# First full kernel: self-attention block, windowed attention recurrence and top-2 expert FFN, pipelined over five engines with hand-placed semaphores

A Trainium2 kernel in raw Bass, reviewed for correctness before it was run.

## The reference

~~~python
import numpy as np
import jax
import jax.numpy as jnp
def _softmax(x, axis=-1):
    return jax.nn.softmax(x, axis=axis)
def _gelu(x):
    return jax.nn.gelu(x, approximate=True)
def _silu(x):
    return jax.nn.silu(x)
def _sigmoid(x):
    return jax.nn.sigmoid(x)
def _layernorm(x, axis=-1, eps=1e-05):
    m = jnp.mean(x, axis=axis, keepdims=True)
    v = jnp.var(x, axis=axis, keepdims=True)
    return (x - m) / jnp.sqrt(v + eps)
def _scatter_add(tgt, idx, src, axis=0):
    return tgt.at[idx].add(src)
def _segment_sum(src, seg, n):
    return jax.ops.segment_sum(src, seg, n)
kernel_name = 'mk_conv_attn_hybrid_d2_conv_nhwc512_r4_12e8d4'
def setup_inputs(seed: int=0):
    np.random.seed(seed)
    _w = jnp.asarray
    def _rec_inputs():
        import jax
        import jax.numpy as jnp
        _gk = jax.random.key(seed)
        x = -0.0003929 + 0.9999 * jax.random.normal(jax.random.fold_in(_gk, 1), (8, 16, 16, 128), jnp.float32)
        return x
    x = _rec_inputs()
    def _L0_conv_setup():
        import jax, jax.numpy as jnp
        import numpy as np
        B, H, W, C = (8, 16, 16, 128)
        D = C // 8
        key = jax.random.key(seed)
        ks = jax.random.split(key, 5)
        scale = 1.0 / np.sqrt(C)
        return {'x': jax.random.normal(ks[0], (B, H, W, C), dtype=jnp.float32), 'Wf': jax.random.normal(ks[1], (C, D), dtype=jnp.float32) * scale, 'bf': jnp.zeros((D,), dtype=jnp.float32), 'Wg': jax.random.normal(ks[2], (C, D), dtype=jnp.float32) * scale, 'bg': jnp.zeros((D,), dtype=jnp.float32), 'Wh': jax.random.normal(ks[3], (C, D), dtype=jnp.float32) * scale, 'bh': jnp.zeros((D,), dtype=jnp.float32), 'Wv': jax.random.normal(ks[4], (D, C), dtype=jnp.float32) * (1.0 / np.sqrt(D)), 'bv': jnp.zeros((C,), dtype=jnp.float32), 'gamma': jnp.float32(0.01)}
    _L0_conv_all = _L0_conv_setup()
    _L0_conv_in = {k: v for k, v in _L0_conv_all.items() if k in ('Wf', 'bf', 'Wg', 'bg', 'Wh', 'bh', 'Wv', 'bv', 'gamma')}
    del _L0_conv_all
    def _L1_attn_setup():
        import jax, jax.numpy as jnp
        from jax import lax
        import numpy as np
        N_STEPS = 5
        key = jax.random.key(seed)
        kH, kv, k1, k2, k3 = jax.random.split(key, 5)
        B, S, D = (32, 128, 128)
        scale = 1.0 / np.sqrt(D)
        return {'H': jax.random.normal(kH, (B, S, D), dtype=jnp.float32), 'v': jax.random.normal(kv, (D, 1), dtype=jnp.float32) * scale, 'W1': jax.random.normal(k1, (D, D), dtype=jnp.float32) * scale, 'W2': jax.random.normal(k2, (D, D), dtype=jnp.float32) * scale, 'W3': jax.random.normal(k3, (D, D), dtype=jnp.float32) * scale}
    _L1_attn_all = _L1_attn_setup()
    _L1_attn_in = {k: v for k, v in _L1_attn_all.items() if k in ('v', 'W1', 'W2', 'W3')}
    del _L1_attn_all
    def _L1_ffn_setup():
        import jax, jax.numpy as jnp
        import numpy as np
        B, S, D, H, E = (4, 512, 128, 256, 8)
        key = jax.random.key(seed)
        ks = jax.random.split(key, 4)
        x = jax.random.normal(ks[0], (B, S, D), jnp.float32)
        Wr = jax.random.normal(ks[1], (E, D), jnp.float32) * 0.02
        br = jnp.zeros((E,), jnp.float32)
        W1 = jax.random.normal(ks[2], (E, D, H), jnp.float32) * 0.02
        b1 = jnp.zeros((E, H), jnp.float32)
        W2 = jax.random.normal(ks[3], (E, H, D), jnp.float32) * 0.02
        b2 = jnp.zeros((E, D), jnp.float32)
        return {'x': x, 'Wr': Wr, 'br': br, 'W1': W1, 'b1': b1, 'W2': W2, 'b2': b2}
    _L1_ffn_all = _L1_ffn_setup()
    _L1_ffn_in = {k: v for k, v in _L1_ffn_all.items() if k in ('Wr', 'br', 'W1', 'b1', 'W2', 'b2')}
    del _L1_ffn_all
    return {'x': x, 'L0_conv_Wf': _L0_conv_in['Wf'], 'L0_conv_bf': _L0_conv_in['bf'], 'L0_conv_Wg': _L0_conv_in['Wg'], 'L0_conv_bg': _L0_conv_in['bg'], 'L0_conv_Wh': _L0_conv_in['Wh'], 'L0_conv_bh': _L0_conv_in['bh'], 'L0_conv_Wv': _L0_conv_in['Wv'], 'L0_conv_bv': _L0_conv_in['bv'], 'L0_conv_gamma': _L0_conv_in['gamma'], 'L1_attn_v': _L1_attn_in['v'], 'L1_attn_W1': _L1_attn_in['W1'], 'L1_attn_W2': _L1_attn_in['W2'], 'L1_attn_W3': _L1_attn_in['W3'], 'L1_ffn_Wr': _L1_ffn_in['Wr'], 'L1_ffn_br': _L1_ffn_in['br'], 'L1_ffn_W1': _L1_ffn_in['W1'], 'L1_ffn_b1': _L1_ffn_in['b1'], 'L1_ffn_W2': _L1_ffn_in['W2'], 'L1_ffn_b2': _L1_ffn_in['b2']}
def reference(x, L0_conv_Wf, L0_conv_bf, L0_conv_Wg, L0_conv_bg, L0_conv_Wh, L0_conv_bh, L0_conv_Wv, L0_conv_bv, L0_conv_gamma, L1_attn_v, L1_attn_W1, L1_attn_W2, L1_attn_W3, L1_ffn_Wr, L1_ffn_br, L1_ffn_W1, L1_ffn_b1, L1_ffn_W2, L1_ffn_b2):
    import jax
    import jax.numpy as jnp
    def _L0_conv_ref(x, Wf, bf, Wg, bg, Wh, bh, Wv, bv, gamma):
        import jax, jax.numpy as jnp
        import numpy as np
        B, H, W, C = (8, 16, 16, 128)
        D = C // 8
        b, h, w, c = x.shape
        n = h * w
        xf = x.reshape(b, n, c)
        f = xf @ Wf + bf
        g = xf @ Wg + bg
        hh = xf @ Wh + bh
        s = jnp.einsum('bnd,bmd->bnm', f, g)
        attn = jax.nn.softmax(s, axis=-1)
        context = jnp.einsum('bnm,bmd->bnd', attn, hh)
        o = gamma * context @ Wv + bv + xf
        return o.reshape(b, h, w, c)
    def _L1_attn_ref(H, v, W1, W2, W3):
        import jax, jax.numpy as jnp
        from jax import lax
        import numpy as np
        N_STEPS = 5
        B, S, D = H.shape
        def step(carry, ht):
            H_prev, H_prev_tilde = carry
            temp = jnp.tanh(H_prev @ W1 + (ht @ W2)[:, None, :] + H_prev_tilde @ W3)
            w_t = jax.nn.softmax(temp @ v, axis=1)
            ht_hat = jnp.sum(H_prev_tilde * w_t, axis=1)
            ht_tilde = ht + jax.nn.relu(ht_hat)
            H_prev = jnp.concatenate([H_prev[:, 1:, :], ht[:, None, :]], axis=1)
            H_prev_tilde = jnp.concatenate([H_prev_tilde[:, 1:, :], ht_tilde[:, None, :]], axis=1)
            return ((H_prev, H_prev_tilde), ht_tilde)
        init = (jnp.zeros((B, N_STEPS, D), H.dtype), jnp.zeros((B, N_STEPS, D), H.dtype))
        _, ys = lax.scan(step, init, jnp.swapaxes(H, 0, 1))
        return jnp.swapaxes(ys, 0, 1)
    def _L1_ffn_ref(x, Wr, br, W1, b1, W2, b2):
        import jax, jax.numpy as jnp
        import numpy as np
        B, S, D, H, E = (4, 512, 128, 256, 8)
        b, s, d = x.shape
        n = b * s
        e = Wr.shape[0]
        xf = x.reshape(n, d)
        logits = xf @ Wr.T + br
        probs = jax.nn.softmax(logits, axis=-1)
        top2_prob, top2_idx = jax.lax.top_k(probs, 2)
        comb = jnp.zeros((n, e), x.dtype).at[jnp.arange(n)[:, None], top2_idx].add(top2_prob)
        h = jax.nn.gelu(jnp.einsum('nd,edh->enh', xf, W1) + b1[:, None, :], approximate=False)
        o = jnp.einsum('enh,ehd->end', h, W2) + b2[:, None, :]
        y = jnp.einsum('ne,end->nd', comb, o)
        return y.reshape(b, s, d)
    def _gn(v, G=32, eps=1e-05):
        B_, H_, W_, C_ = v.shape
        g = v.reshape(B_, H_, W_, G, C_ // G)
        m = jnp.mean(g, axis=(1, 2, 4), keepdims=True)
        s = jnp.var(g, axis=(1, 2, 4), keepdims=True)
        return ((g - m) / jnp.sqrt(s + eps)).reshape(v.shape)
    def _ln_c(v, eps=1e-06):
        m = jnp.mean(v, axis=-1, keepdims=True)
        s = jnp.var(v, axis=-1, keepdims=True)
        return (v - m) / jnp.sqrt(s + eps)
    def _ln_t(v, eps=1e-05):
        m = jnp.mean(v, axis=-1, keepdims=True)
        s = jnp.var(v, axis=-1, keepdims=True)
        return (v - m) / jnp.sqrt(s + eps)
    def _to_tokens(v):
        B_, H_, W_, C_ = v.shape
        return v.reshape(B_, H_ * W_, C_)
    def _from_tokens(t, like):
        return t.reshape(like.shape)
    x = _L0_conv_ref(x, L0_conv_Wf, L0_conv_bf, L0_conv_Wg, L0_conv_bg, L0_conv_Wh, L0_conv_bh, L0_conv_Wv, L0_conv_bv, L0_conv_gamma)
    t = _to_tokens(x)
    t = t + _L1_attn_ref(_ln_t(t), L1_attn_v, L1_attn_W1, L1_attn_W2, L1_attn_W3)
    t = t + _L1_ffn_ref(_ln_t(t), L1_ffn_Wr, L1_ffn_br, L1_ffn_W1, L1_ffn_b1, L1_ffn_W2, L1_ffn_b2)
    x = _from_tokens(t, x)
    return x
_drawn_inputs = setup_inputs
def setup_inputs(seed=0):
    import zlib
    import numpy as np
    out = dict(_drawn_inputs(seed))
    spreads = {'L0_conv_bf': (0.0, 0.8),
     'L0_conv_bg': (0.0, 0.8),
     'L0_conv_bh': (0.0, 0.8),
     'L0_conv_bv': (0.0, 0.1),
     'L1_ffn_br': (0.0, 0.8),
     'L1_ffn_b1': (0.0, 0.8),
     'L1_ffn_b2': (0.0, 0.8)}
    factors = {'L0_conv_Wf': 8.0,
     'L0_conv_Wg': 8.0,
     'L0_conv_Wh': 8.0,
     'L0_conv_Wv': 6.057,
     'L1_ffn_Wr': 8.0,
     'L1_ffn_W1': 8.0,
     'L1_ffn_W2': 8.0}
    for name, (base, spread) in spreads.items():
        noise = np.random.default_rng([zlib.crc32(name.encode()), seed]).standard_normal(out[name].shape)
        drawn = base * np.exp(spread * noise) if base else spread * noise
        out[name] = jnp.asarray(drawn.astype(out[name].dtype))
    for name, factor in factors.items():
        out[name] = (out[name] * factor).astype(out[name].dtype)
    return out
~~~

## The kernel

A first version; none has passed the check yet.

The kernel computes the whole reference in one launch. A prologue runs the per-image self-attention over eight images and leaves the residual stream transposed in `t1T` and the normalised input of the recurrence in `hT`. The 256-step recurrence then runs as a tight chain over PE, ACT and DVE with two-deep buffers. The expert FFN of each finished 16-step tile is spread over the following two tiles, so that its router, up, GELU, down and accumulate work fills the gaps of the chain.

~~~python
from contextlib import ExitStack
import numpy as np
import concourse.bass as bass
from concourse import mybir
F32 = mybir.dt.float32
I32 = mybir.dt.int32
U32 = mybir.dt.uint32
ALU = mybir.AluOpType
ACT = mybir.ActivationFunctionType
AX_X = mybir.AxisListType.X
P = 128
B = 8
S = 256
D = 128
DH = 16
WIN = 5
OLD = WIN - 1
HALF = S // P
TS = 16
TILES = S // TS
E = 8
HID = 256
HH = HID // P
UNITS = E * HH
LEAD = 5
ACC_LAG = 9
W5 = WIN * B
W4 = OLD * B
HCOLS = (S + WIN) * B
STG = (TS + WIN) * B
EPS = 1e-5
NODES = 64
NODE_H = (np.log(22.0) - np.log(1e-8)) / (NODES - 1)
def node_constants():
    a = np.exp(np.log(1e-8) + NODE_H * np.arange(NODES)).astype(np.float32)
    h = np.float32(NODE_H)
    return a, h, float(np.sum(float(h) * np.tanh(a.astype(np.float64))))
def shape_constants():
    a, h, _ = node_constants()
    c = np.zeros((P, 2 * P + 1 + E + W4), np.float32)
    c[:, 0:P] = np.eye(P)
    c[0:NODES, P:2 * P] = h
    c[NODES, P:2 * P] = 1.0
    c[0:NODES, 2 * P] = a / 2
    c[:, 2 * P + 1:2 * P + 1 + E] = np.arange(E)
    for j in range(OLD):
        c[:, 2 * P + 1 + E + j * B:2 * P + 1 + E + (j + 1) * B] = -np.log(OLD - j)
    return c
def build(nc, x, Wf, bf, Wg, bg, Wh, bh, Wv, bv, gamma, v, W1, W2, W3, Wr, br, F1, b1, F2, b2, consts, out):
    K0 = node_constants()[2]
    x_tok_dram = x.rearrange("b h w c -> b (h w) c").rearrange("b (u p) c -> p (b u) c", p=P)
    out_dram = out.rearrange("b h w c -> b (h w) c")
    with ExitStack() as ctx:
        def sb(name, shape, dt=F32):
            return ctx.enter_context(nc.sbuf_tensor(name, shape, dt))
        def pair(name, shape, dt=F32):
            return [sb(f"{name}{i}", shape, dt) for i in range(2)]
        def sem(name):
            return ctx.enter_context(nc.semaphore(name))
        bank = [ctx.enter_context(nc.psum_tensor(f"bank{i}", [P, 512], F32)) for i in range(8)]
        cst = sb("cst", [P, 2 * P + 1 + E + W4])
        ident = cst[:, 0:P]
        fold_w = cst[:, P:2 * P]
        half_nodes = cst[0:NODES, 2 * P:2 * P + 1]
        iota8 = cst[:, 2 * P + 1:2 * P + 1 + E]
        g_init = cst[:, 2 * P + 1 + E:]
        w1 = sb("w1", [P, D])
        w2 = sb("w2", [P, D])
        w3 = sb("w3", [P, D])
        w3h = sb("w3h", [P, D])
        vcol = sb("vcol", [P, 1])
        vrep = sb("vrep", [P, P])
        nvrep = sb("nvrep", [P, P])
        wfg = sb("wfg", [P, 48])
        wh = sb("wh", [P, DH])
        bfg = sb("bfg", [48, 1])
        bhc = sb("bhc", [DH, 1])
        gam = sb("gam", [DH, 1])
        wv = sb("wv", [DH, P])
        bvc = sb("bvc", [P, 1])
        wr_rows = sb("wr_rows", [E, D])
        wrT = sb("wrT", [P, E])
        brb = sb("brb", [P, E])
        f1 = sb("f1", [P, E, HID])
        f2 = sb("f2", [P, UNITS, D])
        b1_rows = sb("b1_rows", [UNITS, P])
        b1T = sb("b1T", [P, UNITS])
        b2s = sb("b2s", [E, D])
        neghalf = sb("neghalf", [P, HALF])
        x_tok = sb("x_tok", [P, B * HALF, D])
        xT = sb("xT", [P, B, S])
        fT = sb("fT", [DH, B, S])
        gT = sb("gT", [DH, B, S])
        hh = sb("hh", [P, B * HALF, DH])
        nmax = pair("nmax", [P, HALF])
        esum = pair("esum", [P, HALF])
        rsum = pair("rsum", [P, HALF])
        prob = pair("prob", [P, HALF, S])
        probT = pair("probT", [P, HALF, S])
        ctxT = pair("ctxT", [DH, S])
        t1T = sb("t1T", [P, S, B])
        bst = pair("bst", [P, HALF, 6])
        bmv = pair("bmv", [P, HALF, 2])
        bve = pair("bve", [P, HALF])
        brs = pair("brs", [P, HALF])
        bnm = pair("bnm", [P, HALF])
        hn = pair("hn", [P, HALF, D])
        hT = sb("hT", [P, S + WIN, B])
        hst = pair("hst", [P, STG])
        T = pair("T", [P, W5])
        th = pair("th", [P, W5])
        GF = pair("GF", [P, W4])
        Z = pair("Z", [NODES, W4])
        Dy = pair("Dy", [P, W5])
        X = pair("X", [P, W5])
        Cm = pair("Cm", [P, W5])
        Q = pair("Q", [P, B])
        hM = pair("hM", [P, B])
        ybuf = pair("ybuf", [P, TS, B])
        t2T = sb("t2T", [P, B, TS])
        acc = pair("acc", [P, D])
        mst = sb("mst", [P, 6])
        mmv = sb("mmv", [P, 2])
        mve = sb("mve", [P, 1])
        mrs = sb("mrs", [P, 1])
        xn = sb("xn", [P, D])
        xnT = pair("xnT", [P, P])
        lg = sb("lg", [P, E])
        top = sb("top", [P, 8])
        topi = sb("topi", [P, 8], U32)
        topf = sb("topf", [P, 8])
        mask0 = sb("mask0", [P, E])
        mask = sb("mask", [P, E])
        dl = sb("dl", [P, E])
        ul = sb("ul", [P, E])
        rl = sb("rl", [P, E])
        r2 = sb("r2", [P, E])
        el = sb("el", [P, E])
        es = sb("es", [P, 1])
        ers = sb("ers", [P, 1])
        comb = pair("comb", [P, E])
        combT = sb("combT", [E, P])
        hid = pair("hid", [P, P])
        psA = bank[0:2]
        psS = bank[2:4]
        psH = bank[4]
        psO = bank[5:7]
        psT = bank[7]
        ld_cst, ld_x, ld_w, ld_attn, ld_ffn = (sem(n) for n in ("ld_cst", "ld_x", "ld_w", "ld_attn", "ld_ffn"))
        prep = sem("prep")
        pads = sem("pads")
        xt_ps, xt_sb, fg_ps, fg_sb, hh_ps, hh_sb = (sem(n) for n in ("xt_ps", "xt_sb", "fg_ps", "fg_sb", "hh_ps", "hh_sb"))
        wt_ps, wt_sb = sem("wt_ps"), sem("wt_sb")
        sc_ps, mx_done, exp_done, rs_done, pn_done = (sem(n) for n in ("sc_ps", "mx_done", "exp_done", "rs_done", "pn_done"))
        pt_ps, pt_sb, cx_ps, cx_sb, o_ps, t1_done = (sem(n) for n in ("pt_ps", "pt_sb", "cx_ps", "cx_sb", "o_ps", "t1_done"))
        tk_ps, bst_done, bmv_done, bve_done, brs_done, bnm_done = (
            sem(n) for n in ("tk_ps", "bst_done", "bmv_done", "bve_done", "brs_done", "bnm_done"))
        hn_done, ht_ps, ht_done = sem("hn_done"), sem("ht_ps"), sem("ht_done")
        hst_loaded = sem("hst_loaded")
        projected = sem("projected")
        temp_ready = sem("temp_ready")
        score_ready = sem("score_ready")
        th_ready = sem("th_ready")
        x8_ready = sem("x8_ready")
        z_ready = sem("z_ready")
        q_ready = sem("q_ready")
        g_ready = sem("g_ready")
        f_ready = sem("f_ready")
        x_ready = sem("x_ready")
        y_ready = sem("y_ready")
        c_ready = sem("c_ready")
        dy_ready = sem("dy_ready")
        hm_ready = sem("hm_ready")
        t2_done, tok_ps, copied, stats, aggr, ve_done, rstd_done, xn_done, xn_ps, xnT_done, lg_ps = (
            sem(n) for n in ("t2_done", "tok_ps", "copied", "stats", "aggr", "ve_done", "rstd_done", "xn_done",
                             "xn_ps", "xnT_done", "lg_ps"))
        lg_done, top_done, topi_done, topf_done, m0_done, mask_done, dl_done, ul_done, rl_done, r2_done, el_done = (
            sem(n) for n in ("lg_done", "top_done", "topi_done", "topf_done", "m0_done", "mask_done", "dl_done",
                             "ul_done", "rl_done", "r2_done", "el_done"))
        es_done, ers_done, comb_done, ct_ps, ct_done, b2_ps, b2_done = (
            sem(n) for n in ("es_done", "ers_done", "comb_done", "ct_ps", "ct_done", "b2_ps", "b2_done"))
        up_ps, gelu_done = sem("up_ps"), sem("gelu_done")
        down_ps, acc_done = sem("down_ps"), sem("acc_done")
        stored = sem("stored")
        N_ATTN, N_FFN = 7, 5
        block = ctx.enter_context(nc.Block())
        def bc(ap, n=WIN):
            return ap.unsqueeze(1).to_broadcast([P, n, B])
        def in5(ap):
            return ap.rearrange("p (w b) -> p w b", b=B)
        def over_tiles(eng, tile):
            for k in range(2):
                tile(k, TS * k, TS, True)
            with eng.Fori(0, (TILES - 2) // 2) as p:
                base = p * (2 * TS)
                tile(2, base + 2 * TS, TS, True)
                tile(3, base + 3 * TS, TS, True)
            tile(TILES, TS * TILES, TS, False)
            tile(TILES + 1, TS * (TILES + 1), LEAD + ACC_LAG, False)
        def experts_step(k, base, i, last):
            j, jb = k - 1, base - TS
            j2, jb2 = k - 2, base - 2 * TS
            has, has2 = j >= 0 and not last, j2 >= 0
            unit = expert = None
            if i >= LEAD and has:
                unit = (j % 2, jb, i - LEAD)
            if i < LEAD and has2:
                unit = (j2 % 2, jb2, i - LEAD + UNITS)
            if i >= ACC_LAG and (i - ACC_LAG) % 2 == 0 and has:
                expert = (j % 2, jb, (i - ACC_LAG) // 2)
            if i < ACC_LAG and (i - ACC_LAG) % 2 == 0 and has2 and (i + TS - ACC_LAG) // 2 < E:
                expert = (j2 % 2, jb2, (i + TS - ACC_LAG) // 2)
            return ((j % 2, jb) if has else None), unit, expert
        @block.sync
        def _(sp):
            sp.dma_start(cst[:, :], consts).then_inc(ld_cst, 16)
            sp.dma_start(x_tok[:, :, :], x_tok_dram).then_inc(ld_x, 16)
            for dst, src in ((w1[:, :], W1), (w2[:, :], W2), (w3[:, :], W3), (vcol[:, :], v)):
                sp.dma_start(dst, src).then_inc(ld_w, 16)
            sp.dma_start(f1[:, :, :], F1.rearrange("e d h -> d e h")).then_inc(ld_ffn, 16)
            sp.dma_start(f2[:, :, :], F2.rearrange("e (u p) d -> p (e u) d", p=P)).then_inc(ld_ffn, 16)
            sp.wait_ge(ht_done, B)
            sp.wait_ge(pads, 1)
            for k in range(2):
                sp.dma_start(hst[k][:, :], hT[:, TS * k:TS * k + TS + WIN, :].rearrange("p t b -> p (t b)")
                             ).then_inc(hst_loaded, 16)
                sp.wait_ge(hst_loaded, 16 * (k + 1))
            def load(m, base):
                sp.wait_ge(th_ready, base + 1)
                sp.wait_ge(hst_loaded, base + TS)
                flat = hT[:, :, :].rearrange("p t b -> p (t b)")
                sp.dma_start(hst[(m + 1) % 2][:, :], flat[:, bass.ds((base + TS) * B, STG)]
                             ).then_inc(hst_loaded, 16)
            def store(j, base):
                sp.wait_ge(acc_done, base + TS)
                sp.wait_ge(b2_done, base + TS)
                sp.dma_start(out_dram[:, bass.ds(base, TS), :], acc[j % 2][:, :]).then_inc(stored, 16)
                sp.wait_ge(stored, base + TS)
            load(1, TS)
            with sp.Fori(0, (TILES - 4) // 2) as p:
                base = p * (2 * TS)
                for m in (2, 3):
                    load(m, base + m * TS)
                    store(m - 2, base + (m - 2) * TS)
            load(TILES - 2, (TILES - 2) * TS)
            for j in range(TILES - 4, TILES):
                store(j, j * TS)
        @block.gpsimd
        def _(pool):
            pool.memset(hT[:, S:S + WIN, :], 0.0).then_inc(pads, 1)
            pool.memset(neghalf[:, :], -0.5).then_inc(pads, 1)
            pool.wait_ge(pads, 2)
            for b in range(B):
                pool.wait_ge(bve_done, b + 1)
                pool.tensor_tensor(brs[b % 2][:, :], bve[b % 2][:, :], neghalf[:, :], ALU.pow).then_inc(brs_done, 1)
            def tile(k, base, steps, chain):
                early, _, _ = experts_step(k, base, 0, k > TILES)
                if early:
                    jb = early[1]
                    pool.wait_ge(ve_done, jb + TS)
                    pool.tensor_tensor(mrs[:, :], mve[:, :], neghalf[:, 0:1], ALU.pow).then_inc(rstd_done, TS)
            over_tiles(pool, tile)
        @block.scalar
        def _(act):
            act.dma_start(wfg[:, 0:DH], Wf).then_inc(ld_attn, 16)
            act.dma_start(wfg[:, 32:32 + DH], Wg).then_inc(ld_attn, 16)
            act.dma_start(wh[:, :], Wh).then_inc(ld_attn, 16)
            act.dma_start(wv[:, :], Wv).then_inc(ld_attn, 16)
            act.dma_start(bfg[0:DH, :], bf.rearrange("(p o) -> p o", o=1)).then_inc(ld_attn, 16)
            act.dma_start(bfg[32:32 + DH, :], bg.rearrange("(p o) -> p o", o=1)).then_inc(ld_attn, 16)
            act.dma_start(bhc[:, :], bh.rearrange("(p o) -> p o", o=1)).then_inc(ld_attn, 16)
            act.dma_start(bvc[:, :], bv.rearrange("(p o) -> p o", o=1)).then_inc(ld_attn, 16)
            act.dma_start(gam[:, :], gamma.partition_broadcast(DH)).then_inc(ld_attn, 16)
            act.dma_start(brb[:, :], br.partition_broadcast(P)).then_inc(ld_ffn, 16)
            act.dma_start(wr_rows[:, :], Wr).then_inc(ld_ffn, 16)
            act.dma_start(b1_rows[:, :], b1.rearrange("e (u p) -> (e u) p", p=P)).then_inc(ld_ffn, 16)
            act.dma_start(b2s[:, :], b2).then_inc(ld_ffn, 16)
            for g in (1, 3):
                act.wait_ge(xt_ps, g + 1)
                act.copy(xT[:, 2 * g:2 * g + 2, :].rearrange("p b s -> p (b s)"), bank[g % 2][:, :]).then_inc(xt_sb, 1)
            act.wait_ge(hh_ps, 1)
            act.copy(hh[:, :, :].rearrange("p i d -> p (i d)"), bank[4][:, 0:B * HALF * DH]).then_inc(hh_sb, 1)
            def exp_rows(b):
                act.wait_ge(mx_done, b + 1)
                if b >= 2:
                    act.wait_ge(pt_ps, b - 1)
                for u in range(HALF):
                    act.activation(prob[b % 2][:, u, :], bank[b % 2][:, u * S:(u + 1) * S], ACT.Exp,
                                   bias=nmax[b % 2][:, u:u + 1], accum_out=esum[b % 2][:, u:u + 1]).then_inc(exp_done, 1)
            def copy_probT(b):
                act.wait_ge(pt_ps, b + 1)
                if b >= 2:
                    act.wait_ge(cx_ps, b - 1)
                act.copy(probT[b % 2][:, :, :].rearrange("p j n -> p (j n)"), bank[2 + b % 2][:, :]).then_inc(pt_sb, 1)
            def normalise(b):
                act.wait_ge(bnm_done, b + 1)
                act.wait_ge(brs_done, b + 1)
                if b >= 2:
                    act.wait_ge(ht_ps, b - 1)
                for u in range(HALF):
                    act.activation(hn[b % 2][:, u, :], bank[6][:, u * P:(u + 1) * P], ACT.Identity,
                                   bias=bnm[b % 2][:, u:u + 1], scale=brs[b % 2][:, u:u + 1]).then_inc(hn_done, 1)
            def copy_hT(b):
                act.wait_ge(ht_ps, b + 1)
                act.copy(hT[:, 0:S, b], bank[7][:, 0:S]).then_inc(ht_done, 1)
            for i in range(B + 3):
                if i < B:
                    exp_rows(i)
                if 0 <= i - 1 < B:
                    copy_probT(i - 1)
                if 0 <= i - 2 < B:
                    normalise(i - 2)
                if 0 <= i - 3 < B:
                    copy_hT(i - 3)
            act.wait_ge(prep, 1)
            act.activation(ul[:, :], vrep[:, 0:E], ACT.Gelu)
            act.wait_ge(projected, 1)
            act.activation(T[1][:, :], psA[1][:, 0:W5], ACT.Tanh).then_inc(temp_ready, 1)
            act.wait_ge(z_ready, 1)
            act.activation(GF[1][0:NODES, :], Z[1][:, :], ACT.Tanh, bias=half_nodes, scale=half_nodes).then_inc(f_ready, 1)
            def tile(k, base, steps, chain):
                for i in range(steps):
                    first = k == 0 and i == 0
                    n = base + i
                    p = (i - 1) % 2
                    early, unit, _ = experts_step(k, base, i, k > TILES)
                    if chain and not first:
                        act.wait_ge(projected, n + 1)
                        act.activation(T[p][:, :], psA[p][:, 0:W5], ACT.Tanh).then_inc(temp_ready, 1)
                    if early and i == 4:
                        act.wait_ge(xn_ps, early[1] + TS)
                        act.copy(xnT[early[0]][:, :], psT[:, 0:P]).then_inc(xnT_done, TS)
                    if early and i == 7:
                        act.wait_ge(dl_done, early[1] + TS)
                        act.activation(ul[:, :], dl[:, :], ACT.Tanh, scale=0.5).then_inc(ul_done, TS)
                    _, before, _ = (experts_step(k, base, i - 1, k > TILES) if i else
                                    experts_step(k - 1, base - TS, TS - 1, k - 1 > TILES))
                    if before:
                        jp, jb, u = before
                        act.wait_ge(up_ps, jb + u + 1)
                        act.activation(hid[u % 2][:, :], psH[:, 0:P], ACT.Gelu, bias=b1T[:, u:u + 1]
                                       ).then_inc(gelu_done, 1)
                    if chain and not first:
                        act.wait_ge(score_ready, n)
                        act.activation(th[p][:, 0:W4], psS[p][:, 0:W4], ACT.Tanh, bias=-K0 / 2, scale=0.5
                                       ).then_inc(th_ready, 1)
                        act.wait_ge(z_ready, n + 1)
                        act.activation(GF[p][0:NODES, :], Z[p][:, :], ACT.Tanh, bias=half_nodes, scale=half_nodes).then_inc(f_ready, 1)
            over_tiles(act, tile)
        @block.tensor
        def _(pe):
            pe.wait_ge(ld_cst, 16)
            pe.wait_ge(ld_x, 16)
            for g in range(4):
                if g >= 2:
                    pe.wait_ge(xt_sb, g - 1)
                for c in range(4):
                    mm = pe.transpose(bank[g % 2][:, c * P:(c + 1) * P], x_tok[:, 4 * g + c, :], ident)
                mm.then_inc(xt_ps, 1)
            pe.wait_ge(xt_sb, 4)
            pe.wait_ge(ld_attn, 16 * 9)
            pe.wait_ge(prep, 1)
            for c in range(4):
                if c >= 2:
                    pe.wait_ge(fg_sb, 2 * (c - 1))
                pe.matmul(bank[2 + c % 2][0:48, :], wfg[:, :], xT[:, 2 * c:2 * c + 2, :].rearrange("p b s -> p (b s)"),
                          start=True, stop=True).then_inc(fg_ps, 1)
            for t in range(B * HALF):
                mm = pe.matmul(bank[4][:, t * DH:(t + 1) * DH], xT[:, t // HALF, (t % HALF) * P:(t % HALF + 1) * P],
                               wh[:, :], start=True, stop=True)
            mm.then_inc(hh_ps, 1)
            pe.wait_ge(ld_ffn, 16 * 6)
            pe.transpose(bank[5][:, 0:E], wr_rows[:, :], ident[0:E, 0:E])
            pe.transpose(bank[5][:, 64:64 + UNITS], b1_rows[:, :], ident[0:UNITS, 0:UNITS]).then_inc(wt_ps, 1)
            pe.wait_ge(fg_sb, 8)
            def scores(b):
                if b >= 2:
                    pe.wait_ge(exp_done, 2 * (b - 1))
                for u in range(HALF):
                    mm = pe.matmul(bank[b % 2][:, u * S:(u + 1) * S], fT[:, b, u * P:(u + 1) * P], gT[:, b, :],
                                   start=True, stop=True)
                mm.then_inc(sc_ps, 1)
            def transpose_prob(b):
                pe.wait_ge(pn_done, b + 1)
                if b >= 2:
                    pe.wait_ge(pt_sb, b - 1)
                for j in range(HALF):
                    for u in range(HALF):
                        mm = pe.transpose(bank[2 + b % 2][:, j * S + u * P:j * S + (u + 1) * P],
                                          prob[b % 2][:, u, j * P:(j + 1) * P], ident)
                mm.then_inc(pt_ps, 1)
            def context(b):
                pe.wait_ge(pt_sb, b + 1)
                pe.wait_ge(hh_sb, 1)
                if b >= 1:
                    pe.wait_ge(cx_sb, b)
                for j in range(HALF):
                    mm = pe.matmul(bank[4][0:DH, 0:S], hh[:, HALF * b + j, :], probT[b % 2][:, j, :],
                                   start=(j == 0), stop=(j == HALF - 1))
                mm.then_inc(cx_ps, 1)
            def project_out(b):
                pe.wait_ge(cx_sb, b + 1)
                pe.wait_ge(wt_sb, 1)
                if b >= 1:
                    pe.wait_ge(t1_done, b)
                pe.matmul(bank[5][:, 0:S], wv[:, :], ctxT[b % 2][:, :], start=True, stop=True).then_inc(o_ps, 1)
            def transpose_t1(b):
                pe.wait_ge(t1_done, b + 1)
                if b >= 1:
                    pe.wait_ge(hn_done, 2 * b)
                    pe.wait_ge(bst_done, 2 * b)
                for u in range(HALF):
                    mm = pe.transpose(bank[6][:, u * P:(u + 1) * P], t1T[:, u * P:(u + 1) * P, b], ident)
                mm.then_inc(tk_ps, 1)
            def transpose_h(b):
                pe.wait_ge(hn_done, 2 * (b + 1))
                if b >= 1:
                    pe.wait_ge(ht_done, b)
                for u in range(HALF):
                    mm = pe.transpose(bank[7][:, u * P:(u + 1) * P], hn[b % 2][:, u, :], ident)
                mm.then_inc(ht_ps, 1)
            for i in range(B + 3):
                if i < B:
                    scores(i)
                if 0 <= i - 1 < B:
                    transpose_prob(i - 1)
                    context(i - 1)
                    project_out(i - 1)
                    transpose_t1(i - 1)
                if 0 <= i - 2 < B:
                    transpose_h(i - 2)
            pe.wait_ge(hst_loaded, 16)
            pe.wait_ge(exp_done, 2 * B)
            pe.wait_ge(ld_w, 16 * 4)
            pe.wait_ge(prep, 2)
            pe.matmul(psA[1][:, 0:W5], w2[:, :], hst[0][:, 0:W5], start=True, stop=True).then_inc(projected, 1)
            def item_sums(i, par, n):
                a, h = psA[i % 2][:, 0:W5], hst[par]
                pe.matmul(a, w2[:, :], h[:, (i + 1) * B:(i + 1 + WIN) * B], start=True, stop=False)
                pe.matmul(in5(a), w1[:, :], bc(h[:, i * B:(i + 1) * B]), start=False, stop=False)
                pe.wait_ge(hm_ready, n + 1)
                pe.matmul(in5(a), w3[:, :], bc(hM[i % 2][:, :]), start=False, stop=False)
            def early_work(i, par, jb):
                if i == 0:
                    pe.wait_ge(t2_done, jb + TS)
                    pe.transpose(psT[:, 0:P], t2T[:, :, :].rearrange("p b t -> p (b t)"), ident).then_inc(tok_ps, TS)
                if i == 3:
                    pe.wait_ge(xn_done, jb + TS)
                    pe.transpose(psT[:, 0:P], xn[:, :], ident).then_inc(xn_ps, TS)
                if i == 4:
                    pe.wait_ge(xnT_done, jb + TS)
                    pe.matmul(psT[:, 0:E], xnT[par][:, :], wrT[:, :], start=True, stop=True).then_inc(lg_ps, TS)
                if i == 10:
                    pe.wait_ge(comb_done, jb + TS)
                    pe.transpose(psT[0:E, 0:P], comb[par][:, :], ident).then_inc(ct_ps, TS)
                if i == 12:
                    pe.wait_ge(ct_done, jb + TS)
                    pe.matmul(psT[:, 0:P], combT[:, :], b2s[:, :], start=True, stop=True).then_inc(b2_ps, TS)
            def tile(k, base, steps, chain):
                for i in range(steps):
                    first = k == 0 and i == 0
                    n = base + i
                    p = (i - 1) % 2
                    early, unit, _ = experts_step(k, base, i, k > TILES)
                    if chain and not first:
                        pe.wait_ge(q_ready, n)
                        pe.matmul(in5(psA[p][:, 0:W5]), w3h[:, :], bc(Q[p][:, :]), start=False, stop=True
                                  ).then_inc(projected, 1)
                        pe.matmul(psS[p][:, 0:W4], nvrep[:, :], T[1 - p][:, B:W5], start=True, stop=False)
                        pe.wait_ge(f_ready, n)
                        pe.wait_ge(g_ready, n)
                        pe.matmul(psS[p][:, 0:W4], fold_w, GF[1 - p][:, :], start=False, stop=False)
                        pe.wait_ge(temp_ready, n + 1)
                        pe.matmul(psS[p][:, 0:W4], vrep[:, :], T[p][:, 0:W4], start=False, stop=True
                                  ).then_inc(score_ready, 1)
                    if chain:
                        if i == 0 and k > 0:
                            pe.wait_ge(hst_loaded, base + TS)
                        item_sums(i, k % 2, n)
                    if early:
                        early_work(i, *early)
                    _, before, _ = (experts_step(k, base, i - 1, k > TILES) if i else
                                    experts_step(k - 1, base - TS, TS - 1, k - 1 > TILES))
                    if before:
                        jp, jb, u = before
                        e, half = u // HH, u % HH
                        pe.wait_ge(gelu_done, jb + u + 1)
                        if half == 0 and not (k == 1 and e < 2):
                            pe.wait_ge(acc_done, jb + 2 * (e - 2) + 2)
                        mm = pe.matmul(psO[e % 2][:, 0:D], hid[u % 2][:, :], f2[:, u, :],
                                       start=(half == 0), stop=(half == HH - 1))
                        if half == HH - 1:
                            mm.then_inc(down_ps, 2)
                    if unit:
                        jp, jb, u = unit
                        if not before:
                            if not (k == 1 and u == 0):
                                pe.wait_ge(gelu_done, jb + u)
                        pe.matmul(psH[:, 0:P], f1[:, u // HH, (u % HH) * P:(u % HH + 1) * P], xnT[jp][:, :],
                                  start=True, stop=True).then_inc(up_ps, 1)
            over_tiles(pe, tile)
        @block.vector
        def _(dve):
            dve.memset(wfg[:, DH:32], 0.0)
            dve.wait_ge(ld_w, 16 * 4)
            dve.tensor_copy(vrep[:, :], vcol[:, 0:1].to_broadcast([P, P])).then_inc(prep, 1)
            dve.wait_ge(xt_ps, 1)
            dve.tensor_copy(xT[:, 0:2, :].rearrange("p b s -> p (b s)"), bank[0][:, :]).then_inc(xt_sb, 1)
            dve.wait_ge(xt_ps, 3)
            dve.tensor_copy(xT[:, 4:6, :].rearrange("p b s -> p (b s)"), bank[0][:, :]).then_inc(xt_sb, 1)
            dve.wait_ge(ld_attn, 16 * 9)
            for c in range(4):
                dve.wait_ge(fg_ps, c + 1)
                for dst, q in ((fT, 0), (gT, 32)):
                    dve.tensor_scalar(dst[:, 2 * c:2 * c + 2, :].rearrange("p b s -> p (b s)"),
                                      bank[2 + c % 2][q:q + DH, :], bfg[q:q + DH, 0:1], None, ALU.add
                                      ).then_inc(fg_sb, 1)
            dve.wait_ge(wt_ps, 1)
            dve.tensor_copy(wrT[:, :], bank[5][:, 0:E])
            dve.tensor_copy(b1T[:, :], bank[5][:, 64:64 + UNITS]).then_inc(wt_sb, 1)
            def row_max(b):
                dve.wait_ge(sc_ps, b + 1)
                if b >= 2:
                    dve.wait_ge(exp_done, 2 * (b - 1))
                dve.tensor_reduce(nmax[b % 2][:, :], bank[b % 2][:, :].rearrange("p (u m) -> p u m", u=HALF),
                                  AX_X, ALU.max, negate=True).then_inc(mx_done, 1)
            def normalise_prob(b):
                dve.wait_ge(exp_done, 2 * (b + 1))
                dve.reciprocal(rsum[b % 2][:, :], esum[b % 2][:, :]).then_inc(rs_done, 1)
                dve.wait_ge(rs_done, b + 1)
                for u in range(HALF):
                    ins = dve.tensor_scalar(prob[b % 2][:, u, :], prob[b % 2][:, u, :], rsum[b % 2][:, u:u + 1], None,
                                            ALU.mult)
                ins.then_inc(pn_done, 1)
            def context(b):
                dve.wait_ge(cx_ps, b + 1)
                if b >= 2:
                    dve.wait_ge(o_ps, b - 1)
                dve.tensor_scalar(ctxT[b % 2][:, :], bank[4][0:DH, 0:S], bhc[:, 0:1], gam[:, 0:1], ALU.add, ALU.mult
                                  ).then_inc(cx_sb, 1)
            def residual(b):
                dve.wait_ge(o_ps, b + 1)
                dve.scalar_tensor_tensor(t1T[:, :, b], bank[5][:, 0:S], bvc[:, 0:1], xT[:, b, :], ALU.add, ALU.add
                                         ).then_inc(t1_done, 1)
            def moments(b):
                dve.wait_ge(tk_ps, b + 1)
                for u in range(HALF):
                    dve.bn_stats(bst[b % 2][:, u, :], bank[6][:, u * P:(u + 1) * P]).then_inc(bst_done, 1)
                dve.wait_ge(bst_done, 2 * (b + 1))
                if b >= 2:
                    dve.wait_ge(bnm_done, b - 1)
                for u in range(HALF):
                    ins = dve.bn_aggr(bmv[b % 2][:, u, :], bst[b % 2][:, u, :])
                ins.then_inc(bmv_done, 1)
                dve.wait_ge(bmv_done, b + 1)
                if b >= 2:
                    dve.wait_ge(brs_done, b - 1)
                dve.tensor_scalar(bve[b % 2][:, :], bmv[b % 2][:, :, 1], EPS, None, ALU.add).then_inc(bve_done, 1)
                dve.wait_ge(brs_done, b + 1)
                if b >= 2:
                    dve.wait_ge(hn_done, 2 * (b - 1))
                dve.scalar_tensor_tensor(bnm[b % 2][:, :], bmv[b % 2][:, :, 0], -1.0, brs[b % 2][:, :], ALU.mult,
                                         ALU.mult).then_inc(bnm_done, 1)
            for i in range(B + 2):
                if i < B:
                    row_max(i)
                    normalise_prob(i)
                if 0 <= i - 1 < B:
                    context(i - 1)
                    residual(i - 1)
                    moments(i - 1)
            for q in range(2):
                dve.memset(th[q][:, W4:W5], 1.0)
                dve.memset(Z[q][:, :], 1.0)
                dve.memset(GF[q][NODES:P, :], 0.0)
                dve.memset(Cm[q][:, :], 0.0)
            dve.memset(Q[0][:, :], 0.0).then_inc(q_ready, 1)
            dve.tensor_scalar(nvrep[:, :], vrep[:, :], -1.0, None, ALU.mult)
            dve.wait_ge(ld_w, 16 * 4)
            dve.tensor_scalar(w3h[:, :], w3[:, :], 0.5, None, ALU.mult).then_inc(prep, 1)
            dve.tensor_copy(GF[1][NODES:P, :], g_init[NODES:P, :]).then_inc(g_ready, 1)
            dve.memset(Z[1][:, :], 1.0).then_inc(z_ready, 1)
            dve.wait_ge(hst_loaded, 16)
            h0 = hst[0][:, 0:B]
            dve.tensor_copy(hM[0][:, :], h0).then_inc(hm_ready, 1)
            dve.tensor_copy(ybuf[0][:, 0, :], h0).then_inc(y_ready, 1)
            dve.tensor_copy(in5(Dy[0][:, :]), bc(h0)).then_inc(dy_ready, 1)
            dve.tensor_copy(hM[1][:, :], hst[0][:, B:2 * B]).then_inc(hm_ready, 1)
            def early_work(i, par, jb):
                n = jb + TS
                if i == 0:
                    dve.wait_ge(y_ready, n)
                    t1 = t1T[:, :, :].rearrange("p t b -> p (t b)")[:, bass.ds(jb * B, TS * B)]
                    dve.tensor_tensor(t2T[:, :, :].rearrange("p b t -> p t b"), in5(t1), ybuf[par][:, :, :], ALU.add
                                      ).then_inc(t2_done, TS)
                if i == 1:
                    dve.wait_ge(tok_ps, n)
                    dve.bn_stats(mst[:, :], psT[:, 0:P]).then_inc(stats, TS)
                    if not isinstance(jb, int) or jb >= 2 * TS:
                        dve.wait_ge(stored, jb - TS)
                    dve.tensor_copy(acc[par][:, :], psT[:, 0:P]).then_inc(copied, TS)
                if i == 2:
                    dve.wait_ge(stats, n)
                    dve.bn_aggr(mmv[:, :], mst[:, :]).then_inc(aggr, TS)
                    dve.wait_ge(aggr, n)
                    dve.tensor_scalar(mve[:, :], mmv[:, 1:2], EPS, None, ALU.add).then_inc(ve_done, TS)
                if i == 3:
                    dve.wait_ge(rstd_done, n)
                    dve.wait_ge(copied, n)
                    dve.tensor_scalar(xn[:, :], acc[par][:, :], mmv[:, 0:1], mrs[:, 0:1], ALU.subtract, ALU.mult
                                      ).then_inc(xn_done, TS)
                if i == 5:
                    dve.wait_ge(lg_ps, n)
                    dve.tensor_tensor(lg[:, :], psT[:, 0:E], brb[:, :], ALU.add).then_inc(lg_done, TS)
                    dve.wait_ge(lg_done, n)
                    dve.max(top[:, :], lg[:, :]).then_inc(top_done, TS)
                if i == 6:
                    dve.wait_ge(top_done, n)
                    dve.tensor_scalar(dl[:, :], lg[:, :], top[:, 0:1], None, ALU.subtract).then_inc(dl_done, TS)
                    dve.max_index(topi[:, :], top[:, :], lg[:, :]).then_inc(topi_done, TS)
                    dve.wait_ge(topi_done, n)
                    dve.tensor_copy(topf[:, :], topi[:, :]).then_inc(topf_done, TS)
                if i == 7:
                    dve.wait_ge(topf_done, n)
                    dve.tensor_scalar(mask0[:, :], iota8, topf[:, 0:1], None, ALU.is_equal).then_inc(m0_done, TS)
                    dve.wait_ge(m0_done, n)
                    dve.scalar_tensor_tensor(mask[:, :], iota8, topf[:, 1:2], mask0[:, :], ALU.is_equal, ALU.add
                                             ).then_inc(mask_done, TS)
                if i == 8:
                    dve.wait_ge(ul_done, n)
                    dve.tensor_scalar(rl[:, :], ul[:, :], -1.0, 1.0, ALU.mult, ALU.add).then_inc(rl_done, TS)
                    dve.wait_ge(rl_done, n)
                    dve.reciprocal(r2[:, :], rl[:, :]).then_inc(r2_done, TS)
                    dve.wait_ge(r2_done, n)
                    dve.tensor_scalar(el[:, :], r2[:, :], 2.0, -1.0, ALU.mult, ALU.add).then_inc(el_done, TS)
                if i == 9:
                    dve.wait_ge(el_done, n)
                    dve.reduce_sum(es[:, :], el[:, :], AX_X).then_inc(es_done, TS)
                    dve.wait_ge(es_done, n)
                    dve.reciprocal(ers[:, :], es[:, :]).then_inc(ers_done, TS)
                    dve.wait_ge(ers_done, n)
                    dve.wait_ge(mask_done, n)
                    dve.scalar_tensor_tensor(comb[par][:, :], el[:, :], ers[:, 0:1], mask[:, :], ALU.mult, ALU.mult
                                             ).then_inc(comb_done, TS)
                if i == 11:
                    dve.wait_ge(ct_ps, n)
                    dve.tensor_copy(combT[:, :], psT[0:E, 0:P]).then_inc(ct_done, TS)
                if i == 13:
                    dve.wait_ge(b2_ps, n)
                    dve.wait_ge(acc_done, jb + 2 * ((i - ACC_LAG) // 2))
                    dve.tensor_tensor(acc[par][:, :], acc[par][:, :], psT[:, 0:P], ALU.add).then_inc(b2_done, TS)
            def add_expert(par, jb, e):
                dve.wait_ge(down_ps, jb + 2 * (e + 1))
                if e == 0:
                    dve.wait_ge(comb_done, jb + TS)
                    dve.wait_ge(copied, jb + TS)
                else:
                    dve.wait_ge(acc_done, jb + 2 * e)
                if e == (13 - ACC_LAG) // 2:
                    dve.wait_ge(b2_done, jb + TS)
                dve.scalar_tensor_tensor(acc[par][:, :], psO[e % 2][:, 0:D], comb[par][:, e:e + 1], acc[par][:, :],
                                         ALU.mult, ALU.add).then_inc(acc_done, 2)
            def tile(k, base, steps, chain):
                for i in range(steps):
                    n = base + i
                    p, q = (i - 1) % 2, i % 2
                    early, _, expert = experts_step(k, base, i, k > TILES)
                    if chain and not (k == 0 and i == 0):
                        dve.wait_ge(th_ready, n)
                        dve.wait_ge(dy_ready, n)
                        dve.scalar_tensor_tensor(X[p][:, 0:B], th[p][:, 0:B], 1.0, Dy[p][:, 0:B], ALU.add, ALU.mult
                                                 ).then_inc(x8_ready, 1)
                        dve.scalar_tensor_tensor(Z[p][:, 0:W4 - B], th[p][0:NODES, B:W4], -1.0, th[p][0:NODES, B:W4],
                                                 ALU.mult, ALU.max).then_inc(z_ready, 1)
                        dve.wait_ge(x8_ready, n)
                        dve.tensor_tensor(Q[q][:, :], X[p][:, 0:B], Cm[p][:, 0:B], ALU.max).then_inc(q_ready, 1)
                        dve.tensor_scalar(GF[p][NODES:P, 0:W4 - B], psS[p][NODES:P, B:W4], -K0, 0.0, ALU.add, ALU.min
                                          ).then_inc(g_ready, 1)
                        dve.wait_ge(q_ready, n + 1)
                        dve.scalar_tensor_tensor(ybuf[k % 2][:, i, :], Q[q][:, :], 0.5, hM[q][:, :], ALU.mult, ALU.add
                                                 ).then_inc(y_ready, 1)
                        dve.scalar_tensor_tensor(X[p][:, B:W5], th[p][:, B:W5], 1.0, Dy[p][:, B:W5], ALU.add, ALU.mult
                                                 ).then_inc(x_ready, 1)
                        dve.wait_ge(x_ready, n)
                        dve.tensor_tensor(Cm[q][:, 0:W4], Cm[p][:, B:W5], X[p][:, B:W5], ALU.subtract
                                          ).then_inc(c_ready, 1)
                        dve.wait_ge(c_ready, n)
                        dve.wait_ge(y_ready, n + 1)
                        dve.scalar_tensor_tensor(in5(Dy[q][:, :]), in5(Cm[q][:, :]), 0.5, bc(ybuf[k % 2][:, i, :]),
                                                 ALU.mult, ALU.add).then_inc(dy_ready, 1)
                        dve.scalar_tensor_tensor(hM[p][:, :], Cm[q][:, 0:B], -0.5, hst[k % 2][:, (i + 1) * B:(i + 2) * B],
                                                 ALU.mult, ALU.add).then_inc(hm_ready, 1)
                    if chain and i == 0 and k > 0:
                        pass
                    if expert:
                        add_expert(*expert)
                    if early:
                        early_work(i, *early)
            over_tiles(dve, tile)
_INS = ["x", "L0_conv_Wf", "L0_conv_bf", "L0_conv_Wg", "L0_conv_bg", "L0_conv_Wh", "L0_conv_bh", "L0_conv_Wv",
        "L0_conv_bv", "L0_conv_gamma", "L1_attn_v", "L1_attn_W1", "L1_attn_W2", "L1_attn_W3", "L1_ffn_Wr",
        "L1_ffn_br", "L1_ffn_W1", "L1_ffn_b1", "L1_ffn_W2", "L1_ffn_b2"]
def kernel(**inputs):
    import numpy as _np
    import concourse.bacc as _bacc
    from concourse import mybir as _mybir
    from concourse.bass_utils import run_bass_kernel_spmd as _run
    nc = _bacc.Bacc("TRN2", target_bir_lowering=False, num_devices=1)
    arrays, args = {}, []
    for name in _INS:
        a = _np.ascontiguousarray(inputs[name])
        arrays[f"in_{name}_dram"] = a
        args.append(nc.dram_tensor(f"in_{name}_dram", a.shape, _mybir.dt.from_np(a.dtype), kind="ExternalInput").ap())
    c = shape_constants()
    arrays["shape_constants_dram"] = c
    args.append(nc.dram_tensor("shape_constants_dram", c.shape, F32, kind="ExternalInput").ap())
    args.append(nc.dram_tensor("out_0_dram", (8, 16, 16, 128), F32, kind="ExternalOutput").ap())
    build(nc, *args)
    r = _run(nc, [arrays], core_ids=[0])
    return r.results[0]["out_0_dram"]
~~~

## The check

The check is the build for the chip, then a run in the instruction-level simulator with its race detector on. The run must end, and the outputs must be finite and agree with the reference within bounds. The ways it can end:

A. it passes
B. a data race: two accesses to the same memory (SBUF, PSUM or DRAM) that nothing orders, a PSUM bank conflict among them
C. a semaphore race: a wait that different increments can meet, or an increment or clear that is not ordered with a wait and can change what the wait sees
D. deadlock or hang: instructions wait on each other for ever, whether the build finds the cycle, the simulator stops, or the run times out
E. NaN or inf turns up in an output or on the way
F. wrong values: finite, but they differ from the reference by more than the check allows
G. a read of memory that was never written or still holds another tile's data, or an access out of bounds
H. the build refuses the kernel: no space, an operand or instruction that the hardware rules do not allow, or a check of the builder such as low-precision accumulation
I. the chip stops the program with an error

## The review, before the run

**Prologue, input transposes (least trusted).** PE writes group g to `bank[g % 2]`. DVE evacuates groups 0 and 2, ACT groups 1 and 3, and both increment the same `xt_sb`. PE reuses the banks behind `pe.wait_ge(xt_sb, g - 1)`.
- For g=2 the wait is `xt_sb >= 1`, which is meant to say that DVE has emptied bank 0. ACT's copy of bank 1 meets it just as well. The two increments have no order between them: DVE first waits for `ld_w`, ACT only for `xt_ps >= 2`.
- For g=3 the value 2 can be DVE's groups 0 and 2, with ACT still reading bank 1.
- Only the last wait, for 4, is unambiguous. This is the only semaphore here that mixes producers and is waited on below its total.
- `ld_ffn` is also mixed (SP and ACT), but it is awaited only at 16*6. `ld_attn` and `ld_w` are awaited at their totals.

**Rest of the prologue, closed.**
- Banks 2/3 are freed by `fg_sb` and `pt_sb`, bank 4 by `hh_sb` and `cx_sb`, bank 5 by `wt_sb` and `t1_done`. Bank 6 is freed by `hn_done` and `bst_done`, bank 7 by `ht_done`.
- `prob` is protected by `pt_ps >= b - 1`, `probT` by `cx_ps`, `ctxT` by `o_ps`.
- `brs` reuse is ordered through `hn_done` → `tk_ps` → `bve_done`.
- ACT and DVE never read one bank unordered; `mx_done` and `bnm_done` separate them.
- `gamma` becomes shape (1,) through `ascontiguousarray`. The bias `bh` is added after the softmax average, which is exact because the rows sum to one.

**Start of the recurrence.** ACT writes `T[1]` and raises `temp_ready` to 1. At n=1 PE issues `pe.matmul(psS[p][:, 0:W4], nvrep[:, :], T[1 - p][:, B:W5], ...)` with p=0. Its earlier waits are `hst_loaded`, `exp_done`, `ld_w`, `prep`, `hm_ready` and `q_ready`; none follows ACT's write. `f_ready` and `temp_ready` are awaited only afterwards, so this is an unordered read after write. Later steps are covered by the previous step's `temp_ready` wait.

**Staging buffer.** At i=0 of tile k≥1 DVE reads `hst[k % 2][:, B:2*B]` for `hM`. It has awaited only `hst_loaded` 16. PE awaits `base + TS`, but after the score matmul that releases DVE's `th_ready`. No path orders stage k's DMA before that read; the branch that could hold a wait contains `pass`. From i=1 on the read is ordered.

**FFN order on DVE.** Each step runs `add_expert` and then `early_work`. At k=1, i=9 `experts_step` gives e=0, so `add_expert` waits for `comb_done >= 16`. That increment exists only in `early_work` at i=9, later in the same DVE stream. The Trainium skill's PSUM page calls the VectorE queue strict FIFO, so the wait can never be met. The same inversion recurs at i=13: e=2 awaits `b2_done`, which that step's `early_work` would raise. A run that reaches n=25 hangs there.

**Counts checked.** `projected`, `z_ready` and `y_ready` reach n+1 after step n, and `hm_ready` reaches n+2, matching their waits. SP issues stages 0 to 15 and stores 0 to 15, one in flight per semaphore. `acc` reuse is guarded by `stored >= jb - TS`. The `psT` handoffs follow the early-work chain.

**Build.** SBUF use is far below the limit, and matmul outputs stay within one bank. The store pairs `[8,16,128]` in DRAM with `[128,128]` in SBUF; the element counts agree, but acceptance depends on the builder. The float bias `-K0 / 2` is a smaller doubt.

**Which comes first.** In time the order is the ambiguous `xt_sb` wait, the `T[1]` read at n=1, the `hst` read at n=16, then the hang at n=25. A detector that judges semaphore waits stops at `xt_sb`. One that follows only the observed increments would probably see DVE's first and stop at `T[1]`.

Chances: A 1%, B 25%, C 47%, D 18%, E 1%, F 1%, G 1%, H 5%, I 1%.

Forecast: C

## The result

The version failed with a semaphore race.

~~~text
SemaphoreRace: Activation (I-201) increments semaphore 108:xt_sb from 1 to 2 and is not ordered after PE (I-970)'s wait for it >= 1, which can be met by DVE (I-2372) (incremented it to 1) and also by this update: on hardware the wait may pass after either.
~~~

## The repair

A later version passed the same check. Against the failing version:

~~~diff
--- before.py
+++ after.py
@@ -148,8 +148,8 @@
         psT = bank[7]
         ld_cst, ld_x, ld_w, ld_attn, ld_ffn = (sem(n) for n in ("ld_cst", "ld_x", "ld_w", "ld_attn", "ld_ffn"))
         prep = sem("prep")
-        pads = sem("pads")
-        xt_ps, xt_sb, fg_ps, fg_sb, hh_ps, hh_sb = (sem(n) for n in ("xt_ps", "xt_sb", "fg_ps", "fg_sb", "hh_ps", "hh_sb"))
+        pads, init = sem("pads"), sem("init")
+        xt_ps, xt_sb, xt_sb_act, fg_ps, fg_sb, hh_ps, hh_sb = (sem(n) for n in ("xt_ps", "xt_sb", "xt_sb_act", "fg_ps", "fg_sb", "hh_ps", "hh_sb"))
         wt_ps, wt_sb = sem("wt_ps"), sem("wt_sb")
         sc_ps, mx_done, exp_done, rs_done, pn_done = (sem(n) for n in ("sc_ps", "mx_done", "exp_done", "rs_done", "pn_done"))
         pt_ps, pt_sb, cx_ps, cx_sb, o_ps, t1_done = (sem(n) for n in ("pt_ps", "pt_sb", "cx_ps", "cx_sb", "o_ps", "t1_done"))
@@ -226,16 +226,17 @@
                              ).then_inc(hst_loaded, 16)
                 sp.wait_ge(hst_loaded, 16 * (k + 1))
             def load(m, base):
+                at = (base + TS) * B
                 sp.wait_ge(th_ready, base + 1)
-                sp.wait_ge(hst_loaded, base + TS)
                 flat = hT[:, :, :].rearrange("p t b -> p (t b)")
-                sp.dma_start(hst[(m + 1) % 2][:, :], flat[:, bass.ds((base + TS) * B, STG)]
+                sp.dma_start(hst[(m + 1) % 2][:, :], flat[:, bass.ds(at, STG)]
                              ).then_inc(hst_loaded, 16)
             def store(j, base):
-                sp.wait_ge(acc_done, base + TS)
-                sp.wait_ge(b2_done, base + TS)
+                end = base + TS
+                sp.wait_ge(acc_done, end)
+                sp.wait_ge(b2_done, end)
+                sp.wait_ge(stored, base)
                 sp.dma_start(out_dram[:, bass.ds(base, TS), :], acc[j % 2][:, :]).then_inc(stored, 16)
-                sp.wait_ge(stored, base + TS)
             load(1, TS)
             with sp.Fori(0, (TILES - 4) // 2) as p:
                 base = p * (2 * TS)
@@ -245,6 +246,7 @@
             load(TILES - 2, (TILES - 2) * TS)
             for j in range(TILES - 4, TILES):
                 store(j, j * TS)
+            sp.wait_ge(stored, TILES * TS)
         @block.gpsimd
         def _(pool):
             pool.memset(hT[:, S:S + WIN, :], 0.0).then_inc(pads, 1)
@@ -277,7 +279,7 @@
             act.dma_start(b2s[:, :], b2).then_inc(ld_ffn, 16)
             for g in (1, 3):
                 act.wait_ge(xt_ps, g + 1)
-                act.copy(xT[:, 2 * g:2 * g + 2, :].rearrange("p b s -> p (b s)"), bank[g % 2][:, :]).then_inc(xt_sb, 1)
+                act.copy(xT[:, 2 * g:2 * g + 2, :].rearrange("p b s -> p (b s)"), bank[g % 2][:, :]).then_inc(xt_sb_act, 1)
             act.wait_ge(hh_ps, 1)
             act.copy(hh[:, :, :].rearrange("p i d -> p (i d)"), bank[4][:, 0:B * HALF * DH]).then_inc(hh_sb, 1)
             def exp_rows(b):
@@ -353,11 +355,12 @@
             pe.wait_ge(ld_x, 16)
             for g in range(4):
                 if g >= 2:
-                    pe.wait_ge(xt_sb, g - 1)
+                    pe.wait_ge((xt_sb, xt_sb_act)[g % 2], 1)
                 for c in range(4):
                     mm = pe.transpose(bank[g % 2][:, c * P:(c + 1) * P], x_tok[:, 4 * g + c, :], ident)
                 mm.then_inc(xt_ps, 1)
-            pe.wait_ge(xt_sb, 4)
+            pe.wait_ge(xt_sb, 2)
+            pe.wait_ge(xt_sb_act, 2)
             pe.wait_ge(ld_attn, 16 * 9)
             pe.wait_ge(prep, 1)
             for c in range(4):
@@ -466,6 +469,8 @@
                         pe.wait_ge(q_ready, n)
                         pe.matmul(in5(psA[p][:, 0:W5]), w3h[:, :], bc(Q[p][:, :]), start=False, stop=True
                                   ).then_inc(projected, 1)
+                        if k == 0 and i == 1:
+                            pe.wait_ge(temp_ready, 1)
                         pe.matmul(psS[p][:, 0:W4], nvrep[:, :], T[1 - p][:, B:W5], start=True, stop=False)
                         pe.wait_ge(f_ready, n)
                         pe.wait_ge(g_ready, n)
@@ -570,16 +575,17 @@
                     residual(i - 1)
                     moments(i - 1)
             for q in range(2):
-                dve.memset(th[q][:, W4:W5], 1.0)
-                dve.memset(Z[q][:, :], 1.0)
-                dve.memset(GF[q][NODES:P, :], 0.0)
-                dve.memset(Cm[q][:, :], 0.0)
+                dve.memset(th[q][:, W4:W5], 1.0).then_inc(init, 1)
+                dve.memset(Cm[q][:, :], 0.0).then_inc(init, 1)
+            dve.memset(Z[0][:, :], 1.0).then_inc(init, 1)
+            dve.memset(GF[0][NODES:P, :], 0.0).then_inc(init, 1)
             dve.memset(Q[0][:, :], 0.0).then_inc(q_ready, 1)
             dve.tensor_scalar(nvrep[:, :], vrep[:, :], -1.0, None, ALU.mult)
             dve.wait_ge(ld_w, 16 * 4)
             dve.tensor_scalar(w3h[:, :], w3[:, :], 0.5, None, ALU.mult).then_inc(prep, 1)
             dve.tensor_copy(GF[1][NODES:P, :], g_init[NODES:P, :]).then_inc(g_ready, 1)
             dve.memset(Z[1][:, :], 1.0).then_inc(z_ready, 1)
+            dve.wait_ge(init, 6)
             dve.wait_ge(hst_loaded, 16)
             h0 = hst[0][:, 0:B]
             dve.tensor_copy(hM[0][:, :], h0).then_inc(hm_ready, 1)
@@ -688,14 +694,14 @@
                         dve.wait_ge(y_ready, n + 1)
                         dve.scalar_tensor_tensor(in5(Dy[q][:, :]), in5(Cm[q][:, :]), 0.5, bc(ybuf[k % 2][:, i, :]),
                                                  ALU.mult, ALU.add).then_inc(dy_ready, 1)
+                        if i == 0:
+                            dve.wait_ge(hst_loaded, base + TS)
                         dve.scalar_tensor_tensor(hM[p][:, :], Cm[q][:, 0:B], -0.5, hst[k % 2][:, (i + 1) * B:(i + 2) * B],
                                                  ALU.mult, ALU.add).then_inc(hm_ready, 1)
-                    if chain and i == 0 and k > 0:
-                        pass
+                    if early:
+                        early_work(i, *early)
                     if expert:
                         add_expert(*expert)
-                    if early:
-                        early_work(i, *early)
             over_tiles(dve, tile)
 _INS = ["x", "L0_conv_Wf", "L0_conv_bf", "L0_conv_Wg", "L0_conv_bg", "L0_conv_Wh", "L0_conv_bh", "L0_conv_Wv",
         "L0_conv_bv", "L0_conv_gamma", "L1_attn_v", "L1_attn_W1", "L1_attn_W2", "L1_attn_W3", "L1_ffn_Wr",
~~~

## Which parts matter

Each of these was run through the same check:

- the repair without its part at lines 229 to 248 (from `sp.wait_ge(th_ready, base + 1)`) of the failing version: passed the check
- the repair without its part at lines 360 to 360 (from `pe.wait_ge(xt_sb, 4)`) of the failing version: deadlocked ("DeadlockException: Deadlock detected! / simulate(): machine quiescent with 35 timeline(s) still parked — deadlock: /   core 0 I-146: parked on SemWait { wait: SyncWait { sync_type: semaphore, id: 131, ant_name: Some("bve_done"), wait_mode: sem_ge_imm, wait_value: Some(1), wait_reg: None }, receive_overhead_ns: 35 }")
- the repair without its part at lines 469 to 576 (from `pe.matmul(psS[p][:, 0:W4], nvrep[:, :], T[1 - p][:, B:W5], start=True,`) of the failing version: failed with a data race ("RaceCondition: Single-core race (core 0) / WRITE(GF1) without proper synchronization with prior op WRITE(GF1) which is DVE instruction #117, but this WRITE is only synchronized with DVE instructions through #109. / Prior Instruction I-2593 : DVE Memset out=[dt.float32@GF1_set+2048:[[32, 64], [1, 32]]] mode=Const constant=0 ")
- the repair without its part at lines 583 to 698 (from `dve.wait_ge(hst_loaded, 16)`) of the failing version: failed with a data race ("RaceCondition: Single-core race (core 0) / READ(hst1) without proper synchronization with prior op WRITE(hst1) that updates hst_loaded to 32, but this READ only waited on hst_loaded >= 16. The prior op is SDMA packets on HWDGE queue of SP (qSPDynamicHW) engines 0,1,2,3,4,5,6,7,8,9,10,11,12,13,14,15 (#9 on engine 0). / Prior Instruction I-64 :  SP DMACopy wait:S[hst_loaded]>=16 out=[dt.float32@hst1_set:[[168, 128], [1, 168]]] in=[dt.float32@hT_set+128:[[2088, 128], [1, 168]]] queue=qSPDynamicHW mode=Copy oob_is_err=True cce_op=AluOpType.bypass single_pack")
- only the part of the repair at lines 151 to 152 (from `pads = sem("pads")`) of the failing version: failed with a semaphore race, as before
- only the part of the repair at lines 229 to 248 (from `sp.wait_ge(th_ready, base + 1)`) of the failing version: failed with a semaphore race, as before

## Why

**The fault.** The input transposes use banks 0 and 1 in turn. PE writes group g to `bank[g % 2]`. DVE empties groups 0 and 2 from bank 0, and ACT empties groups 1 and 3 from bank 1. Both engines post to one semaphore:

- DVE: `bank[0][:, :]).then_inc(xt_sb, 1)`
- ACT: `bank[g % 2][:, :]).then_inc(xt_sb, 1)`

PE guards reuse with `pe.wait_ge(xt_sb, g - 1)`. For g=2 this asks for a value of at least 1 before PE overwrites bank 0. The wait needs DVE's copy of group 0.

After PE has posted `xt_ps` 1 and 2, both copies may run. DVE also waits for `ld_w`, while ACT first issues its own DMAs; nothing orders the two. In the run DVE (I-2372) made the value 1 and released PE (I-970). ACT (I-201) then moved it from 1 to 2. ACT's increment is not ordered after PE's wait and could have met it alone, which is what the message says.

By the code, g=3 has the same weakness: the value 2 can consist of DVE's groups 0 and 2 while ACT still reads bank 1. No message names that wait. The last wait, for 4, is the full total and is sound.

**What removes it.** The repair gives ACT its own counter, `xt_sb_act`, and PE waits on `(xt_sb, xt_sb_act)[g % 2]` for 1. For g=2 only DVE's first copy can make that true, and for g=3 only ACT's first copy. This orders the right reader before the overwrite, so it is a cure and not a silenced check.

The final wait must be split as well. Without that part, PE keeps `pe.wait_ge(xt_sb, 4)`, which stands after the four groups of transposes and before the projection matmuls. `xt_sb` now receives only DVE's two increments, so 4 is never reached, and that run deadlocked. The parked instruction it prints waits for `bve_done` 1, a wait in the gpsimd stream. DVE would post that increment only after scores that PE issues behind its blocked wait.

The declarations alone left the semaphore race as before, since no increment or wait had changed.

**What has other purposes.**

- Lines 229 to 248, the SP loads and stores: the repair passes without them, and alone they leave the race. They are not needed.
- Lines 469 to 576: without them the check reports two unordered DVE writes of GF1. The failing version clears `GF[q][NODES:P, :]` and then copies `g_init` into `GF[1]` with no wait for the clear between; the `ld_w` wait that stands there does not order the two. This is a separate fault behind the first.
- Lines 583 to 698: without them the check reports a read of `hst1` ordered only behind `hst_loaded` 16, while the load raises it to 32. By the code this is DVE's `hM` read at tile 1, step 0. This too is separate.

**What is not settled.** The new `temp_ready` wait shares a part with the GF1 change, and the wait on `init` and the swap of `early_work` and `add_expert` share a part with the `hst` wait. None was run alone. By the code, the old order hangs: in DVE order at n=25, `add_expert` waits for `comb_done` 16 and stands before the `early_work` that raises it. No run above reaches that point with the old order. No run isolates the new ACT increment or the per-bank PE wait; however, the runs that kept both passed or failed elsewhere, with no semaphore race reported.

## On a chip

Yes, it could do harm: if ACT's increment lands first, PE may overwrite bank 0 before or while DVE reads it, so that `xT` for images 0 and 1 is wrong. The Trainium skill's PSUM page says that a TensorE write and a VectorE read of one bank and quadrant at the same time raise a collision error and that the reader mostly gets wrong data. That ACT can be first rests on the code and the tool's wording; no chip run is shown.

## The review in hindsight

The forecast was right, and for the right line. The deciding step was: "For g=2 the wait is `xt_sb >= 1`, which is meant to say that DVE has emptied bank 0. ACT's copy of bank 1 meets it just as well." It named both producers, checked that nothing orders them, and set the partial wait apart from the sound wait for the total. It also foresaw the `hst` read that a later run reported.

There is one real gap. The review said that a detector following only observed increments would probably "stop at `T[1]`". It had not compared the DVE setup writes with each other. `dve.memset(GF[q][NODES:P, :], 0.0)` and the later `dve.tensor_copy(GF[1][NODES:P, :], g_init[NODES:P, :])` write the same bytes on one engine with no wait for the first between. The run without lines 469 to 576, which lacks the `temp_ready` wait too, reported GF1. The hang at n=25 follows from the code, but no run reached it.

## What to carry to other kernels

When two engines post to one semaphore, a wait below the total may be met without the increment it is meant to wait for. Give each producer its own semaphore wherever a partial count frees a particular bank or buffer, and change every wait on the old total with it, or the kernel deadlocks. Check setup code for two writes to the same bytes on one engine as well: program order alone did not satisfy the race detector here.
